# A change to a kernel

A Trainium2 kernel in raw Bass. Each change is traced through the code before it is run; then its result is given, and at the end why.

## The inputs

From the reference program:

~~~python
kernel_name = 'mk_audio_tower_d1_tok_audfeat512_r4_853c15'
~~~

The reference program's inputs, by name, type and shape:

~~~text
x: float32 [8, 64, 1000]
L0_tok_W1: float32 [202, 808]
L0_tok_b1: float32 [808]
L0_tok_W2: float32 [808, 128]
L0_tok_b2: float32 [128]
L0_attn_A: float32 [32, 32]
L0_attn_B: float32 [32, 128]
L0_attn_C: float32 [128, 32]
L0_attn_D: float32 [128]
L0_attn_log_dt: float32 [128]
L0_attn_W_out: float32 [128, 128]
L0_attn_b_out: float32 [128]
L0_ffn_Wuz: float32 [256, 128]
L0_ffn_buz: float32 [256]
L0_ffn_Wwz: float32 [256, 256]
L0_ffn_bwz: float32 [256]
L0_ffn_Wur: float32 [256, 128]
L0_ffn_bur: float32 [256]
L0_ffn_Wwr: float32 [256, 256]
L0_ffn_bwr: float32 [256]
L0_ffn_Wu: float32 [256, 128]
L0_ffn_bu: float32 [256]
L0_ffn_Ww: float32 [256, 256]
L0_ffn_bw: float32 [256]
L0_ffn_Wo: float32 [128, 256]
L0_ffn_bo: float32 [128]
~~~

## The kernel

This version passes the check below. Parts that the changes do not touch are left out, as marked.

~~~python
from contextlib import ExitStack
import concourse.bass as bass
from concourse import mybir
ALU = mybir.AluOpType
ACT = mybir.ActivationFunctionType
F32 = mybir.dt.float32
BF16 = mybir.dt.bfloat16
F16 = mybir.dt.float16
U32 = mybir.dt.uint32
AX = mybir.AxisListType.X
HALF_PI = 1.5707963267948966
TINY = 1e-30
# ... lines 13 to 26 stand in the diff
W_CLAMP = 60000.0
OUT_AT, NORM_AT, TRANSPOSE_AT, LOGIT_AT, GATES_AT = 2, 4, 5, 6, 7
LAST_ROWS_AT = 2
def audio_tower(nc, x, W1, b1, W2, b2, A, Bm, C, D, log_dt, W_out, b_out,
                Wuz, buz, Wwz, bwz, Wur, bur, Wwr, bwr, Wu, bu, Ww, bw, Wo, bo, dft, out):
    NB, NC, LEN = x.shape
    KP = dft.shape[0]
    PATCH = 2 * KP
    NS = LEN // PATCH
    NF = PATCH // 2 + 1
    T = NC * NS
    NT = T * NB
    HID = W1.shape[1]
    DM = W2.shape[1]
    N = A.shape[0]
    H = Wwz.shape[0]
    KH = H // 128
    CH = 16
    CT = CH * NB
    NCH = T // CH
    MC = -(-HID // 128)
    ML = HID - 128 * (MC - 1)
    NP = 4
# ... lines 50 to 52 left out
    QS = (-(-PT // CT) + 1) // 2, (PT // CT) // 2
    NG = 2 * NP
    GM = QS[0] * CT
    S0 = -(-NS // 2)
    assert CT == 128 and DM == 128 and KH == 2 and CP * NB == 128 and PT % CT == 0 and HT <= 512 and H == 256
    with ExitStack() as ctx:
# ... lines 59 to 78 left out
        expo_ln = sb("expo_ln", [128, QS[0]])
        W1_sb = sb("W1_sb", [NF, 2, HID])
        W2_sb = sb("W2_sb", [128, MC, DM])
# ... lines 82 to 88 left out
        ones_sq = sb("ones_sq", [N, N])
# ... lines 90 to 96 left out
        mv = sb("mv", [128, QS[0], 2])
        var_eps = sb("var_eps", [128, QS[0]])
        rstd = sb("rstd", [128, QS[0]])
# ... lines 100 to 105 left out
        C_sb = sb("C_sb", [DM, N])
        WCT = sb("WCT", [N, DM])
        Dcol = sb("Dcol", [DM, 1])
        A_sb = sb("A_sb", [N, N])
        AT = sb("AT", [N, N])
        B_sb = sb("B_sb", [N, DM])
        dtrow = sb("dtrow", [1, DM])
        dtsum = sb("dtsum", [1, 1])
        dtcol = sb("dtcol", [128, 1])
        negdt = sb("negdt", [128, 1])
        Mt = sb("Mt", [N, 2, N])
        sq = sb("sq", [N, N])
        sqsum = sb("sqsum", [N, 1])
        scale0 = sb("scale0", [N, 1])
        negMT = sb("negMT", [128, N])
        eye = sb("eye", [128, N])
        eye2 = sb("eye2", [128, N])
        XY = sb("XY", [128, 2, N])
        Dn = sb("Dn", [128, N])
        AbarT = sb("AbarT", [128, N])
        BbarT = sb("BbarT", [DM, N])
# ... lines 127 to 164 left out
        def bank(i, p=128, w=512):
            return ps[0:p, i, 0:w]
        def ps_patT(k, g, h):
            return bank(k + (4 if (g, h) == (0, 1) else 0), KP)
        def ps_re(g, h):
            return bank(6 if (g, h) == (0, 1) else 2, NF, HT)
        def ps_im(g, h):
            return bank(7 if (g, h) == (0, 1) else 3, NF, HT)
        ps_hid = [bank(4), bank(5)]
        ps_out, ps_row = bank(6), bank(7)
        ps_gate = [bank(4 + g, 128, SW) for g in range(3)]
        ps_s = [bank(0, N, CT // 2), bank(3, N, CT // 2)]
        ps_p = bank(2, 128, CT)
        ps_x = [bank(1, 128, CT), ps_p]
        ps_o = bank(7, 128, DM)
# ... lines 180 to 214 left out
        b_psum = sem("b_psum")
# ... lines 216 to 224 left out
        mv_done = sem("mv_done")
        ve_done = sem("ve_done")
        rstd_done = sem("rstd_done")
# ... lines 228 to 237 left out
        bar_done = sem("bar_done")
# ... lines 239 to 264 left out
        rh_lo_done = sem("rh_lo_done")
        zg_done = sem("zg_done")
        zh_done = sem("zh_done")
        hchunk_done = sem("hchunk_done")
        o_psum = sem("o_psum")
        logit_done = sem("logit_done")
        tanho_done = sem("tanho_done")
        sigo_done = sem("sigo_done")
        res_done = sem("res_done")
        out_dma = sem("out_dma")
        def tile(t, g):
            return t[:, PT * g:PT * (g + 1)]
        def half_of(t, h):
            return t[:, h * HT:(h + 1) * HT]
        def patches(h):
            s0, s1 = (0, S0) if h == 0 else (S0, NS)
            return s0, s1, slice(128 * s0, 128 * s1)
        def group(n):
            return PT * (n // 2) + (n % 2) * GM, QS[n % 2]
        def msize(m):
            return 128 if m < MC - 1 else ML
        def gate_cols(m):
# ... lines 287 to 302 stand in the diff
                        SLOTS[n, m, slot] = taken
                        taken += 1
# ... lines 305 to 311 stand in the diff
            return bank(b, N, N), bank(b, N, 2 * N)
        OUT_T = out.rearrange("b t d -> t b d")
        def scan(v, dst):
            return v.tensor_tensor_scan(out=dst, data0=coef[:].rearrange("p s i -> p (s i)"),
                                        data1=addend[:].rearrange("p s i -> p (s i)"), initial=0.0,
                                        op0=ALU.mult, op1=ALU.add)
        block = ctx.enter_context(nc.Block())
        @block.sync
        def _(sp):
            def load(g):
                sp.dma_start(x_sb[:, g, :], x[:, CP * g:CP * (g + 1), :]).then_inc(x_in[g], 16)
            load(0)
            sp.dma_start(dft_sb[:], dft).then_inc(dft_in, 16)
            load(1)
            sp.dma_start(B_sb[:], Bm).then_inc(ssm_in, 16)
            sp.dma_start(C_sb[:], C).then_inc(ssm_in, 16)
            sp.dma_start(Dcol[:], D.rearrange("(d a) -> d a", a=1)).then_inc(ssm_in, 16)
            sp.dma_start(Wout_sb[:], W_out).then_inc(ssm_in, 16)
            for i, v in enumerate((b2, b_out, bo)):
                sp.dma_start(vec_rows[:, i, :], v.rearrange("(a d) -> a d", a=1)).then_inc(ssm_in, 16)
            for g in range(2, NP):
                load(g)
            sp.dma_start(W1_sb[:], W1.rearrange("(k p) h -> p k h", p=NF)).then_inc(tok_in, 16)
            sp.dma_start(W2_sb[:, 0:MC - 1, :],
                         W2[0:128 * (MC - 1), :].rearrange("(m p) d -> p m d", p=128)).then_inc(tok_in, 16)
            sp.dma_start(W2_sb[0:ML, MC - 1, :], W2[128 * (MC - 1):HID, :]).then_inc(tok_in, 16)
# ... lines 338 to 348 left out
        def _(pool):
# ... lines 350 to 356 left out
            pool.memset(expo_ln[:], -0.5).then_inc(consts, 1)
            for z in (XY[:].rearrange("p a n -> p (a n)"), Dn[:], negMT[:], AbarT[:], states[:]):
# ... lines 359 to 366 left out
            pool.tensor_copy(eye[:], ident[:, 0:N]).then_inc(bf_ident, 1)
            pool.tensor_scalar(eye2[:], ident[:, 0:N], 2.0, None, ALU.mult).then_inc(bf_ident, 1)
            pool.dma_start(bias_rows[0:MC - 1, :],
                           b1[0:128 * (MC - 1)].rearrange("(m p) -> m p", p=128)).then_inc(rows_in, 16)
            pool.dma_start(bias_rows[MC - 1:MC, 0:ML],
                           b1[128 * (MC - 1):HID].rearrange("(m p) -> m p", m=1)).then_inc(rows_in, 16)
            for i, v in enumerate((bur, buz, bu, bwr, bwz, bw)):
                r = MC + KH * i
                pool.dma_start(bias_rows[r:r + KH, :],
                               v.rearrange("(m p) -> m p", p=128)).then_inc(rows_in, 16)
            def tangent(g):
                for h in range(2):
                    v = half_of(absim[:, g, :], h)
                    pool.wait_ge(rden_done, 2 * g + h + 1)
                    pool.wait_ge(absim_done, 2 * g + h + 1)
                    pool.tensor_tensor(v, v, half_of(rdenom, h), ALU.mult).then_inc(tang_done, 1)
            def fold(g):
                for h in range(2):
                    pool.wait_ge(atan_done, 2 * g + h + 1)
                    pool.tensor_tensor(half_of(neghalf[:, g, :], h), half_of(absim[:, g, :], h),
                                       half_of(neghalf[:, g, :], h), ALU.subtract).then_inc(fold_done, 1)
            def split_weights(g):
                src = wT[:, g, :]
                part = [w.rearrange("p k h -> p (k h)") for w in (w_first[:, g], w_rest[:, 0, g], w_rest[:, 1, g])]
                pool.wait_ge(wT_done, g + 1)
                pool.tensor_scalar(part[0], src, W_CLAMP, -W_CLAMP, ALU.min, ALU.max).then_inc(wp_done, 1)
                pool.wait_ge(wp_done, 4 * g + 1)
                pool.tensor_tensor(wres[:], src, part[0], ALU.subtract).then_inc(wp_done, 1)
                pool.wait_ge(wp_done, 4 * g + 2)
                pool.tensor_copy(part[1], wres[:]).then_inc(wp_done, 1)
                pool.wait_ge(wp_done, 4 * g + 3)
                pool.tensor_tensor(part[2], wres[:], part[1], ALU.subtract).then_inc(wp_done, 1)
# ... lines 399 to 414 stand in the diff
                src = gin[:, s0:s0 + CH // 2, g, :]
                part = [gparts[:, i, s0:s0 + CH // 2, g, :] for i in range(3)]
                pool.wait_ge(gin_done, 6 * c + 2 * g + 2)
                pool.sem_inc(pool_passed, 1)
                pool.tensor_copy(part[0], src).then_inc(gp_chain, 1)
                pool.wait_ge(gp_chain, base + 1)
                pool.tensor_tensor(gres[:], src, part[0], ALU.subtract).then_inc(gp_chain, 1)
                pool.wait_ge(gp_chain, base + 2)
                pool.sem_inc(pool_passed, 1)
                pool.tensor_copy(part[1], gres[:]).then_inc(gp_chain, 1)
                pool.wait_ge(gp_chain, base + 3)
                pool.tensor_tensor(part[2], gres[:], part[1], ALU.subtract).then_inc(gp_chain, 1)
            def post(c):
                pool.wait_ge(mv2_done, c + 1)
                pool.sem_inc(pool_passed, 1)
                pool.tensor_scalar(vare2[:], mv2[:, 1:2], EPS, None, ALU.add).then_inc(ve2_done, 1)
                pool.wait_ge(ve2_done, c + 1)
                pool.tensor_tensor(rstd2[:], vare2[:], expo_ln[:, 0:1], ALU.pow).then_inc(rstd2_done, 1)
                pool.tensor_copy(hres[:, bass.ds(c * DM, DM)], h2[:]).then_inc(h2_stored, 1)
            def copy_states(c, half):
                s0 = half * (CH // 2)
                pool.wait_ge(h_full, CH * c + s0 + CH // 2)
# ... lines 437 to 440 left out
            def result(c, first):
                pool.wait_ge(tanho_done, c + 1)
                pool.sem_inc(pool_passed, 1)
                pool.tensor_scalar(sig_o[:], tanh_o[:], 0.5, 0.5, ALU.mult, ALU.add).then_inc(sigo_done, 1)
# ... lines 445 to 448 left out
                pool.tensor_tensor(res[:], sig_o[:], hres[:, bass.ds(c * DM, DM)],
                                   ALU.add).then_inc(res_done, 1)
# ... lines 451 to 470 left out
            for n in range(1, NG):
# ... lines 472 to 474 left out
                if n == NG - 1:
# ... lines 476 to 479 left out
                if n == NG - 3:
                    split_weights(0)
                if n == NG - 2:
# ... lines 483 to 486 left out
            tok_head(NG - 1)
# ... lines 488 to 495 left out
        def _(act):
# ... lines 497 to 530 left out
            def newton(i):
                ps_nt, ps_nx = newton_bank(i)
                if i % 2 == 0:
                    act.wait_ge(nt_psum, i // 2 + 1)
                    a.activation(Dn[0:N, :], ps_nt, ACT.Copy).then_inc(dn_done, 1)
                else:
                    act.wait_ge(nx_psum, i // 2 + 1)
                    a.activation(XY[0:N].rearrange("p a n -> p (a n)"), ps_nx, ACT.Copy).then_inc(xy_done, 1)
            for h in range(2):
                copy_patches(0, h)
            act.wait_ge(dt_in, 16)
            a.activation(dtrow[:], dtrow[:], ACT.Exp).then_inc(su_act, 1)
            act.wait_ge(su_pe, 1)
            a.activation(dtcol[:], bank(3)[:, 0:1], ACT.Copy, scale=1.0 / DM).then_inc(su_act, 1)
            act.wait_ge(consts, 14)
            load_table(0, ACT.Sqrt)
            for h in range(2):
                abs_re(0, h)
                square_re(0, h)
                square_im(0, h)
                abs_im(0, h)
            newton(0)
            magnitude(0)
            newton(1)
            load_table(1, ACT.Arctan)
            newton(2)
            act.wait_ge(su_pe, 3)
            a.activation(WoutT[:], bank(5)[:, 0:128], ACT.Copy).then_inc(su_act, 1)
            a.activation(biasT[:], bank(4)[:, 0:32], ACT.Copy).then_inc(su_act, 1)
# ... lines 560 to 572 stand in the diff
                k1 = k % (CH // 2)
                a.activation(states[0:N, k * NB:(k + 1) * NB], ps_s[k // (CH // 2)][:, k1 * NB:(k1 + 1) * NB],
                             ACT.Tanh).then_inc(s_done, 1)
            def copy_weights(i):
                act.wait_ge(su_pe, 4 + i)
                if i < 3:
                    a.activation(wT[:, i, :], bank(WEIGHT_BANKS[i]), ACT.Copy,
                                 scale=W_SCALE * (0.5 if i == 2 else 1.0)).then_inc(wT_done, 1)
                elif i == 3:
                    a.activation(WuT[:, 0:4, :].rearrange("p a d -> p (a d)"), bank(WEIGHT_BANKS[3]), ACT.Copy,
                                 scale=G_SCALE).then_inc(wT_done, 1)
                else:
                    b = WEIGHT_BANKS[4]
                    a.activation(WuT[:, 4:6, :].rearrange("p a d -> p (a d)"), ps[:, b, 0:256], ACT.Copy,
                                 scale=G_SCALE)
                    a.activation(WoT[:].rearrange("p a d -> p (a d)"), ps[:, b, 256:512], ACT.Copy,
                                 scale=1.0 / H_SCALE).then_inc(wT_done, 1)
            def copy_xT(n):
                t0, nq = group(n)
                act.wait_ge(xT_psum, n + 1)
                a.activation(xlnT[:, t0:t0 + nq * CT], ps_row[:, 0:nq * CT], ACT.Copy).then_inc(xT_copied, 1)
            def copy_x2T(c):
                act.wait_ge(x2T_psum, c + 1)
                a.activation(x2T[:], ps_p, ACT.Copy).then_inc(x2T_done, 1)
            def copy_gin(c, i, first):
                g, m = i // KH, i % KH
                act.wait_ge(gx_psum, 3 * KH * c + i + 1)
                if not first and i == 0:
                    act.wait_ge(gp_chain, 24 * c)
                a.activation(gin[:, :, g, gate_cols(m)],
                             ps_x[i % 2].rearrange("p (t b) -> p t b", b=NB),
                             ACT.Identity, bias=gbias[:, i:i + 1]).then_inc(gin_done, 1)
            def serial(n, m, slot):
                if (n, m, slot) in SLOTS:
                    newton(SLOTS[n, m, slot])
                if (n, m, slot) in SCANS:
                    k = SCANS[n, m, slot]
                    ssm_tanh(k // CH, k % CH)
            for n in range(NG):
                nt = group(n)[1] * CT
                g = n // 2 + 1
                for m in range(MC):
                    p = MC * n + m
                    k = msize(m)
                    serial(n, m, 0)
# ... lines 618 to 625 stand in the diff
                            abs_re(g, 0)
                        if m == 2:
                            square_re(g, 0)
                            square_im(g, 0)
                            abs_im(g, 0)
                        if m == 3:
# ... lines 632 to 637 stand in the diff
                    if n % 2 == 1 and g < NP and m == ATAN_PIECE:
                        arctangent(g)
                    if n % 2 == 1 and g + 1 < NP and m in (4, 6):
# ... lines 641 to 656 stand in the diff
                    t = CH * c + j
                    act.wait_ge(r_psum, t + 1)
                    a.activation(tanh_r[:], ps_gate[0], ACT.Tanh, scale=0.5 / G_SCALE).then_inc(r_done, 1)
                    act.wait_ge(z_psum, t + 1)
                    a.activation(tanh_z[:], ps_gate[1], ACT.Tanh, scale=0.5 / G_SCALE).then_inc(z_done, 1)
                    if scan_2 and j < CH - 1:
                        ssm_tanh(c + 2, j + 1)
                    if scan_3 and j == CH - 1:
                        ssm_tanh(c + 3, 0)
                    act.wait_ge(c_psum, t + 1)
                    a.activation(addend[:, :, 0], ps_gate[2], ACT.Tanh, scale=1.0 / G_SCALE).then_inc(c_done, 1)
                    if not out_before and j == LAST_ROWS_AT + 1:
                        copy_xT(NG - 1)
                    if post_next and j == TRANSPOSE_AT + 1:
                        copy_x2T(c + 1)
                    if post_next and 0 <= j - GATES_AT - 1 < 3 * KH:
                        copy_gin(c + 1, j - GATES_AT - 1, False)
                    if out_before and j == LOGIT_AT + 1:
                        act.wait_ge(logit_done, c)
                        a.activation(tanh_o[:], logit[:], ACT.Tanh, scale=0.5).then_inc(tanho_done, 1)
            body(0, False, True, True, True)
            with act.Fori(1, NCH - 3) as c:
# ... lines 679 to 685 left out
        def _(dve):
            v = nc.vector
            def copy_patches(g, h):
# ... lines 689 to 692 left out
                v.tensor_scalar(patT[:, 1, cols], ps_patT(1, g, h)[:, 0:cols.stop - cols.start], 0.0, None,
                                ALU.add).then_inc(patT1_copied, 1)
            def read_spectra(g, h):
                cols = slice(h * HT, (h + 1) * HT)
                dve.wait_ge(spec_psum, 2 * g + h + 1)
                v.tensor_scalar(imag[:, g, cols], ps_im(g, h), 0.0, None, ALU.add).then_inc(im_read, 1)
                dve.wait_ge(absre_done, 2 * g + h + 1)
                v.tensor_scalar(neghalf[:, g, cols], ps_re(g, h), 0.0, HALF_PI, ALU.is_lt, ALU.mult).then_inc(re_read, 1)
            def add_power(g, h):
                dve.wait_ge(re2_im2, 4 * g + 2 * h + 2)
                v.scalar_tensor_tensor(out=half_of(power, h), in0=half_of(re2, h), scalar=TINY_POWER,
                                       in1=half_of(im2, h), op0=ALU.max, op1=ALU.add).then_inc(power_done, 1)
            def denominator(g):
                for h in range(2):
                    dve.wait_ge(mag_done, 2 * g + h + 1)
                    v.scalar_tensor_tensor(out=half_of(denom, h), in0=half_of(absre, h), scalar=TINY,
                                           in1=half_of(tile(magT, g), h), op0=ALU.max,
                                           op1=ALU.add).then_inc(den_done, 1)
# ... lines 711 to 735 left out
            v.tensor_scalar(negdt[:], dtcol[:], -0.5, None, ALU.mult).then_inc(su_dve, 1)
# ... lines 737 to 739 left out
            for i, src in enumerate((AT, A_sb)):
                v.scalar_tensor_tensor(out=Mt[:, i, :], in0=src[:], scalar=negdt[0:N, :], in1=eye[0:N, :],
                                       op0=ALU.mult, op1=ALU.add).then_inc(su_dve, 1)
            dve.wait_ge(su_dve, 6)
            v.tensor_tensor(sq[:], Mt[:, 0, :], Mt[:, 0, :], ALU.mult).then_inc(su_dve, 1)
            v.tensor_scalar(negMT[0:N, :], Mt[:, 0, :], -1.0, None, ALU.mult).then_inc(su_dve, 1)
# ... lines 746 to 750 left out
            v.reciprocal(scale0[:], bank(5)[0:N, 0:1]).then_inc(su_dve, 1)
            dve.wait_ge(su_dve, 10)
            v.tensor_scalar(XY[0:N].rearrange("p a n -> p (a n)"), Mt[:].rearrange("p a n -> p (a n)"),
                            scale0[:, 0:1], None, ALU.mult).then_inc(su_dve, 1)
# ... lines 755 to 761 left out
            v.tensor_tensor(bsum[:], biasT[:, MC:MC + 3 * KH], biasT[:, MC + 3 * KH:MC + 6 * KH],
                            ALU.add).then_inc(su_dve, 1)
            dve.wait_ge(su_dve, 12)
            v.tensor_scalar(gbias[:], bsum[:], G_SCALE, None, ALU.mult).then_inc(su_dve, 1)
            v.tensor_scalar(WDT[:], WoutT[:], Dcol[:, 0:1], None, ALU.mult).then_inc(su_dve, 1)
            dve.wait_ge(tok_in, 48)
            v.tensor_scalar(W1_sb[:, 1, :], W1_sb[:, 1, :], 2.0, None, ALU.mult).then_inc(su_dve, 1)
# ... lines 769 to 771 left out
            def residual(n):
                t0, nq = group(n)
                dve.wait_ge(y0_psum, n + 1)
                dve.wait_ge(h1b_done, n + 1)
                v.tensor_tensor(hres[:, t0:t0 + nq * DM], ps_row[:, 0:nq * DM],
                                h1b[:, 0:nq, :].rearrange("p q d -> p (q d)"), ALU.add).then_inc(y0_read, 1)
            def add_rows(n):
                nq = group(n)[1]
# ... lines 780 to 783 left out
                for q in range(nq):
                    last = v.tensor_tensor(h1[:, q, :], ps_out[:, q * DM:(q + 1) * DM], b2_bc[:], ALU.add)
                last.then_inc(out_read, 1)
            def moments(n):
                nq = group(n)[1]
                dve.wait_ge(out_read, n + 1)
                for q in range(nq):
# ... lines 791 to 793 left out
                for q in range(nq):
                    last = v.bn_aggr(mv[:, q, :], stats[:, q, :])
                last.then_inc(mv_done, 1)
            def norm(n):
                dve.wait_ge(rstd_done, n + 1)
                for q in range(group(n)[1]):
                    last = v.tensor_scalar(xln[:, q, :], h1[:, q, :], mv[:, q, 0:1], rstd[:, q:q + 1],
                                           ALU.subtract, ALU.mult)
                last.then_inc(xln_done, 1)
            def post_h2(c, first):
                dve.wait_ge(p_psum, c + 1)
                if not first:
                    dve.wait_ge(h2_stored, c)
                v.tensor_tensor(h2[:], ps_p, hres[:, bass.ds(c * DM, DM)], ALU.add).then_inc(h2_done, 1)
            def post_stats(c):
                dve.wait_ge(h2_done, c + 1)
                v.bn_stats(stats2[:], h2[:]).then_inc(st2_done, 1)
            def post_aggr(c):
                dve.wait_ge(st2_done, c + 1)
                dve.sem_inc(dve_passed, 1)
                v.bn_aggr(mv2[:], stats2[:]).then_inc(mv2_done, 1)
            def post_norm(c):
                dve.wait_ge(rstd2_done, c + 1)
                v.tensor_scalar(x2[:], h2[:], mv2[:, 0:1], rstd2[:, 0:1], ALU.subtract,
                                ALU.mult).then_inc(x2_done, 1)
            def discretize():
                dve.wait_ge(xy_done, NEWTON)
# ... lines 821 to 827 stand in the diff
                    post_norm(0)
                if n:
                    add_rows(n - 1)
                if n % 2 == 1 and g < NP:
                    invert(g, 1)
                if n:
                    moments(n - 1)
                    norm(n - 1)
                if n == SCAN_FROM[0]:
                    discretize()
                if n % 2 == 0 and g < NP:
                    read_spectra(g, 0)
                    add_power(g, 0)
                    read_spectra(g, 1)
                    add_power(g, 1)
                    denominator(g)
                    invert(g, 0)
                if n % 2 == 1 and g < NP:
                    sign(g)
                    if g + 1 < NP:
                        copy_patches(g + 1, 0)
                    angle(g)
                if n:
                    residual(n - 1)
                if n == NG - 2:
# ... lines 853 to 857 left out
            add_rows(NG - 1)
            def body(c, first, last):
                for j in range(CH):
# ... lines 861 to 863 left out
                    v.scalar_tensor_tensor(out=rh_hi[:], in0=tanh_r[:], scalar=1.0, in1=h_prev,
                                           op0=ALU.add, op1=ALU.mult).then_inc(rh_hi_done, 1)
                    v.scalar_tensor_tensor(out=rh[:], in0=tanh_r[:], scalar=1.0, in1=h_prev,
                                           op0=ALU.add, op1=ALU.mult).then_inc(rh_full, 1)
# ... lines 868 to 870 left out
                    v.tensor_scalar(zgate[:], tanh_z[:], 0.5, 0.5, ALU.mult, ALU.add).then_inc(zg_done, 1)
                    v.tensor_scalar(coef[:, :, 1], tanh_z[:], -0.5 * H_SCALE, 0.5 * H_SCALE, ALU.mult, ALU.add).then_inc(zh_done, 1)
                    dve.wait_ge(zg_done, t + 1)
                    v.tensor_tensor(addend[:, :, 1], zgate[:], h_prev, ALU.mult).then_inc(zh_done, 1)
# ... lines 875 to 885 left out
                    if first and j == 0:
                        moments(NG - 1)
                    if first and j == LAST_ROWS_AT - 1:
                        norm(NG - 1)
                    if first and j == LAST_ROWS_AT + 3:
                        residual(NG - 1)
# ... lines 892 to 899 left out
                    if not first and j == LOGIT_AT:
                        dve.wait_ge(o_psum, c)
                        v.tensor_tensor(logit[:], ps_o, bo_bc[:], ALU.add).then_inc(logit_done, 1)
# ... lines 903 to 907 left out
            v.tensor_tensor(logit[:], ps_o, bo_bc[:], ALU.add).then_inc(logit_done, 1)
        @block.tensor
        def _(pe):
            mm, tr = nc.tensor.matmul, nc.tensor.transpose
            def transposes(g, h):
                s0, s1, cols = patches(h)
                if h == 0:
                    pe.wait_ge(x_in[g], 16)
                if 2 * g + h > 1:
                    pe.wait_ge(patT0_copied, 2 * g + h)
                    pe.wait_ge(patT1_copied, 2 * g + h)
                for k in range(2):
                    for sg in range(s0, s1):
                        n0 = sg * PATCH + k * KP
                        last = tr(ps_patT(k, g, h)[:, (sg - s0) * 128:(sg - s0 + 1) * 128],
                                  x_sb[:, g, n0:n0 + KP], ident[:])
                last.then_inc(patT_psum, 1)
            def spectra(g, h):
# ... lines 926 to 934 left out
                for part, dst in ((0, ps_re(g, h)), (1, ps_im(g, h))):
                    for k in range(2):
                        v = patT[:, k, :].rearrange("p (s b c) -> p c s b", s=NS, b=NB)
                        last = mm(dst, dft_sb[:, k, part, :], v[:, h * (CP // 2):(h + 1) * (CP // 2)],
                                  start=k == 0, stop=k == 1)
                last.then_inc(spec_psum, 1)
            def wait_newton(i):
                pe.wait_ge(xy_done if i % 2 else dn_done, i // 2 + 1)
            def newton(i):
                ps_nt, ps_nx = newton_bank(i)
                if i:
                    wait_newton(i - 1)
                if i % 2 == 0:
                    mm(ps_nt, eye2[:], eye[:], start=True, stop=False)
                    mm(ps_nt, negMT[:], XY[:, 0, :], start=False, stop=True).then_inc(nt_psum, 1)
                else:
                    mm(ps_nx[:, 0:N], XY[:, 1, :], Dn[:], start=True, stop=True)
                    mm(ps_nx[:, N:2 * N], Dn[:], XY[:, 1, :], start=True, stop=True).then_inc(nx_psum, 1)
            pe.wait_ge(consts, 1)
            for h in range(2):
                transposes(0, h)
            pe.wait_ge(su_dve, 2)
            pe.wait_ge(consts, 14)
            mm(bank(3)[:, 0:1], ones_row[:], dtsum[:], start=True, stop=True).then_inc(su_pe, 1)
            spectra(0, 0)
            pe.wait_ge(su_dve, 9)
            mm(bank(5)[0:N, 0:1], ones_sq[:], sqsum[:], start=True, stop=True).then_inc(sq_psum, 1)
            spectra(0, 1)
            transposes(1, 0)
            pe.wait_ge(ssm_in, 16 * 7)
            pe.wait_ge(re_read, 1)
            mm(bank(2)[:, 0:3 * DM], ones_row[:], vec_rows[:].rearrange("p a d -> p (a d)"),
               start=True, stop=True).then_inc(su_pe, 1)
            pe.wait_ge(rows_in, 16 * 8)
            pe.wait_ge(su_dve, 11)
            tr(bank(4)[:, 0:32], bias_rows[:], ident[0:32, 0:32])
            tr(bank(5)[:, 0:128], Wout_sb[:], ident[:]).then_inc(su_pe, 1)
# ... lines 972 to 979 stand in the diff
                   stop=False, skip_group_check=True)
            def ssm_step(c, k, first=False):
                if not first:
                    pe.wait_ge(s_done, CH * c + k)
                k0, k1 = (k - 1) % CH, k % (CH // 2)
                mm(ps_s[k // (CH // 2)][:, k1 * NB:(k1 + 1) * NB], AbarT[:], states[:, k0 * NB:(k0 + 1) * NB],
                   start=False, stop=(k1 == CH // 2 - 1), skip_group_check=True).then_inc(s_psum, 1)
            def ssm_out(c, first):
                pe.wait_ge(s_done, CH * (c + 1))
                if not first:
                    pe.wait_ge(gin_done, 3 * KH * c)
                mm(ps_p, states[0:N, :], WCT[:], start=True, stop=True).then_inc(p_psum, 1)
            def transpose_x2(c):
                pe.wait_ge(x2_done, c + 1)
                tr(ps_p, x2[:], ident[:]).then_inc(x2T_psum, 1)
            def gate_inputs(c, i, first):
                if i == 0:
                    pe.wait_ge(x2T_done, c + 1)
                    if not first:
                        pe.wait_ge(gin_done, 3 * KH * c)
                if i >= 2:
                    pe.wait_ge(gin_done, 3 * KH * c + i - 1)
                mm(ps_x[i % 2], WuT[:, i, :], x2T[:], start=True, stop=True).then_inc(gx_psum, 1)
            def transpose_weights(i):
# ... lines 1004 to 1010 left out
                if i < 3:
                    for k in range(KH):
                        for m in range(KH):
                            last = tr(bank(b)[:, k * H + m * 128:k * H + (m + 1) * 128],
                                      wnat[:, i, m, k * 128:(k + 1) * 128], ident[:])
                elif i == 3:
                    for u in range(4):
                        last = tr(bank(b)[:, u * 128:(u + 1) * 128], wunat[:, u // 2, u % 2, :], ident[:])
                else:
                    for u in range(4, 6):
                        tr(bank(b)[:, (u - 4) * 128:(u - 3) * 128], wunat[:, u // 2, u % 2, :], ident[:])
                    for k in range(KH):
                        last = tr(bank(b)[:, 256 + k * 128:384 + k * 128], wonat[:, k * 128:(k + 1) * 128],
                                  ident[:])
                last.then_inc(su_pe, 1)
            def serial(n, m, slot):
                if (n, m, slot) in SLOTS:
                    i = SLOTS[n, m, slot]
                    if n % 2 and (m, slot) == (0, 0):
                        pe.wait_ge(re_read, min(n + 3, 2 * NP))
                    if n and n % 2 == 0 and (m, slot) == (0, 0):
                        pe.wait_ge(y0_read, n - 1)
                    newton(i)
                if (n, m, slot) in SCANS:
                    k = SCANS[n, m, slot]
                    if k == 0:
                        pe.wait_ge(bar_done, 2)
                        pe.wait_ge(wct_done, 1)
                        ssm_input(0, 0)
                        ssm_input(0, 1)
                    if k == CH:
                        pe.wait_ge(wT_done, 5)
                        ssm_out(0, True)
                        ssm_input(1, 0)
                        ssm_input(1, 1)
                    ssm_step(k // CH, k % CH, k == 0)
            def up(n, m, half):
                t0, nq = group(n)
                p = MC * n + m
                k = msize(m)
                feats = (magT, angT)[half]
                last = mm(ps_hid[p % 2][0:k, 0:nq * CT], W1_sb[:, half, m * 128:m * 128 + k],
                          feats[:, t0:t0 + nq * CT], start=half == 0, stop=half == 1)
                if half == 1:
                    last.then_inc(hid_psum, 1)
            def down(n, m):
                nq = group(n)[1]
                p = MC * n + m
# ... lines 1059 to 1062 left out
                for q in range(nq):
                    last = mm(ps_out[:, q * DM:(q + 1) * DM], hid[0:k, p % 2, q * 128:(q + 1) * 128],
                              W2_sb[0:k, m, :], start=(m == 0 and q == 0), stop=(m == MC - 1),
                              skip_group_check=True)
                if m == MC - 1:
                    last.then_inc(out_psum, 1)
            def transpose_x(n):
                pe.wait_ge(xln_done, n + 1)
                if n:
                    pe.wait_ge(y0_read, n)
                for q in range(group(n)[1]):
                    last = tr(ps_row[:, q * 128:(q + 1) * 128], xln[:, q, :], ident[:])
                last.then_inc(xT_psum, 1)
            def skip(n):
                t0, nq = group(n)
                pe.wait_ge(xT_copied, n + 1)
                for q in range(nq):
                    last = mm(ps_row[:, q * DM:(q + 1) * DM], xlnT[:, t0 + q * CT:t0 + (q + 1) * CT], WDT[:],
                              start=(q == 0), stop=(q == nq - 1), skip_group_check=True)
                last.then_inc(y0_psum, 1)
            pe.wait_ge(su_dve, 15)
            for n in range(NG):
                g = n // 2 + 1
                shared = n % 2 == 0 and n < NG - 2 and n > 0
                if n % 2 == 0:
# ... lines 1088 to 1094 stand in the diff
                    if n % 2 == 0 and g < NP and m in (0, 2):
# ... lines 1096 to 1108 stand in the diff
                    if n == NG - 1 and m in FIRST_GATES:
                        for i in FIRST_GATES[m]:
                            gate_inputs(0, i, True)
                    if n % 2 == 1 and g + 1 < NP and m in (3, 5):
# ... lines 1113 to 1126 stand in the diff
                if j % (CH // 2) == 0:
                    pe.wait_ge(gp_chain, 24 * c + 12 * (j // (CH // 2)) + 4 * g + 4)
                for i in range(3):
                    mm(ps_gate[g], ident_bf[:], gparts[:, i, j, g, :], start=(i == 0), stop=False,
                       skip_group_check=True)
            def recur_hi(g, state):
                for m in range(KH):
                    for k in range(KH):
                        for w in (w_first[:, g, k], w_rest[:, 0, g, k], w_rest[:, 1, g, k]):
                            mm(ps_gate[g][:, gate_cols(m)], w[:, m * 128:(m + 1) * 128],
                               state[:, k * NB:(k + 1) * NB], start=False, stop=False, skip_group_check=True)
            def recur_lo(g, state):
                for m in range(KH):
                    for k in range(KH):
                        last = mm(ps_gate[g][:, gate_cols(m)], w_first[:, g, k, m * 128:(m + 1) * 128],
                                  state[:, k * NB:(k + 1) * NB], start=False, stop=(m, k) == (KH - 1, KH - 1),
                                  skip_group_check=True)
                return last
            def output_product(c, k):
                if k == 0:
                    pe.wait_ge(hchunk_done, 2 * c + 2)
                last = mm(ps_o, hchunk[:, k].rearrange("p t b -> p (t b)"), WoT[:, k, :],
# ... lines 1149 to 1158 left out
            def body(c, out_before, post_next, scan_2, scan_3):
                for j in range(CH):
# ... lines 1161 to 1168 left out
                    if start_of_all:
                        pe.wait_ge(out_read, NG)
# ... lines 1171 to 1191 left out
                    if not out_before and j == LAST_ROWS_AT:
                        transpose_x(NG - 1)
                    if not out_before and j == LAST_ROWS_AT + 2:
                        skip(NG - 1)
# ... lines 1196 to 1246 left out
~~~

## The check

Each version is built for the chip and then run in the instruction-level simulator with its race detector on. The run must end, and the outputs must be finite and agree with the reference within bounds. A version can fail by a data race, a semaphore race, a deadlock, NaN or inf, wrong values, a read of memory that it has not written, or a refusal by the build. The simulator fills memory that was never written with NaN and refuses most reads of bytes that still belong to an earlier tile.

## Change 1, to the kernel above

~~~diff
--- before.py
+++ after.py
@@ -13,14 +13,13 @@
 TINY_POWER = 1e-34
 EPS = 1e-5
 NEWTON = 40
-EARLY = 16
-EARLY_ATAN = 10
-XT_PIECE, SKIP_PIECE = 4, 6
+EARLY = 9
+XT_PIECE, SKIP_PIECE = (4, 5), 6
 SQRT_PIECE, ATAN_PIECE = 4, 2
-SCAN_FROM = 5, 3
-WEIGHTS_AT = {(5, 3): 0, (5, 4): 1, (5, 5): 2, (5, 6): 3, (6, 0): 4}
+SCAN_FROM = 5, 4
+WEIGHTS_AT = {(5, 4): 0, (5, 5): 1, (5, 6): 2, (6, 0): 3, (6, 1): 4}
 WEIGHT_BANKS = (1, 2, 1, 2, 1)
-FIRST_GATES = {2: (0, 1), 4: (2, 3), 6: (4, 5)}
+FIRST_GATES = {1: (0,), 2: (1,), 3: (2,), 4: (3,), 5: (4, 5)}
 W_SCALE = 2.0 ** 8
 H_SCALE = 2.0 ** 14
 G_SCALE = W_SCALE * H_SCALE
@@ -287,16 +286,18 @@
             return slice(m * NB, (m + 1) * NB)
         HALVES = 2 * NEWTON
         def blocked(n, m, slot):
-            if n in (2, 4) and slot == 1 and m in (XT_PIECE, SKIP_PIECE):
+            if slot == 1 and (n % 2 or n >= NG - 2 or m not in (1, 2, 3)):
+                return True
+            if n in (2, 4) and slot == 2 and m in (XT_PIECE[0], SKIP_PIECE):
                 return True
             if n in (0, 2, 4) and (m, slot) == (SQRT_PIECE + 2, 0):
                 return True
-            return n in (1, 3, 5) and (m, slot) in ((ATAN_PIECE + 1, 1), (ATAN_PIECE + 2, 0))
+            return n in (1, 3, 5) and (m, slot) in ((ATAN_PIECE + 1, 2), (ATAN_PIECE + 2, 0))
         SLOTS, taken = {}, EARLY
         SCANS, scanned = {}, 0
         for n in range(NG):
             for m in range(MC):
-                for slot in range(2):
+                for slot in range(3):
                     if blocked(n, m, slot):
                         continue
                     if taken < HALVES:
@@ -305,7 +306,7 @@
                     if (n, m) >= SCAN_FROM and scanned < 2 * CH:
                         SCANS[n, m, slot] = scanned
                         scanned += 1
-        assert taken == HALVES and scanned == 2 * CH and (SCAN_FROM[0], SCAN_FROM[1] - 1, 1) not in SLOTS
+        assert taken == HALVES and scanned == 2 * CH and (SCAN_FROM[0], SCAN_FROM[1] - 1, 2) not in SLOTS
         def newton_bank(i):
             at = [key[0] for key, j in SLOTS.items() if j == i]
             b = 2 if at and (at[0] % 2) else 7
@@ -399,16 +400,16 @@
                 pool.wait_ge(wp_done, 4 * g + 4)
             def tok_head(n):
                 nq = group(n)[1]
+                pool.wait_ge(mv_done, n + 1)
+                pool.tensor_scalar(var_eps[:, 0:nq], mv[:, 0:nq, 1], EPS, None, ALU.add).then_inc(ve_done, 1)
+                pool.wait_ge(ve_done, n + 1)
+                pool.tensor_tensor(rstd[:, 0:nq], var_eps[:, 0:nq], expo_ln[:, 0:nq], ALU.pow).then_inc(rstd_done, 1)
                 if n:
                     pool.wait_ge(y0_read, n)
                 pool.wait_ge(out_read, n + 1)
                 for q in range(nq):
                     last = pool.tensor_tensor(h1b[:, q, :], h1[:, q, :], bout_bc[:], ALU.add)
                 last.then_inc(h1b_done, 1)
-                pool.wait_ge(mv_done, n + 1)
-                pool.tensor_scalar(var_eps[:, 0:nq], mv[:, 0:nq, 1], EPS, None, ALU.add).then_inc(ve_done, 1)
-                pool.wait_ge(ve_done, n + 1)
-                pool.tensor_tensor(rstd[:, 0:nq], var_eps[:, 0:nq], expo_ln[:, 0:nq], ALU.pow).then_inc(rstd_done, 1)
             def split(c, half, g):
                 s0 = half * (CH // 2)
                 base = 24 * c + 12 * half + 4 * g
@@ -560,13 +561,11 @@
             a.activation(b2_bc[:], bank(2)[:, 0:DM], ACT.Copy)
             a.activation(bout_bc[:], bank(2)[:, DM:2 * DM], ACT.Copy).then_inc(su_act, 1)
             a.activation(bo_bc[:], bank(2)[:, 2 * DM:3 * DM], ACT.Copy).then_inc(su_act, 1)
-            for i in range(3, EARLY_ATAN):
+            for i in range(3, EARLY):
                 newton(i)
             copy_patches(1, 0)
             arctangent(0)
             load_table(2, ACT.Gelu)
-            for i in range(EARLY_ATAN, EARLY):
-                newton(i)
             copy_patches(1, 1)
             def ssm_tanh(c, k):
                 act.wait_ge(s_psum, CH * c + k + 1)
@@ -618,8 +617,14 @@
                     act.wait_ge(hid_psum, p + 1)
                     a.activation(hid[0:k, p % 2, 0:nt], ps_hid[p % 2][0:k, 0:nt], ACT.Gelu,
                                  bias=biasT[0:k, m:m + 1]).then_inc(gelu_done, 1)
+                    if n == NG - 1 and m == 0:
+                        copy_x2T(0)
+                    if n == NG - 1 and m - 1 in FIRST_GATES:
+                        for i in FIRST_GATES[m - 1]:
+                            copy_gin(0, i, True)
                     serial(n, m, 1)
-                    if n and m == XT_PIECE:
+                    serial(n, m, 2)
+                    if n and m == XT_PIECE[n % 2]:
                         copy_xT(n - 1)
                     if n % 2 == 0 and g < NP:
                         if m == 1:
@@ -632,6 +637,7 @@
                             abs_re(g, 1)
                             square_re(g, 1)
                             square_im(g, 1)
+                        if m == SQRT_PIECE + 1:
                             abs_im(g, 1)
                         if m == SQRT_PIECE:
                             magnitude(g)
@@ -641,16 +647,9 @@
                         copy_patches(g + 1, m // 2 - 2)
                     if (n, m) in WEIGHTS_AT:
                         copy_weights(WEIGHTS_AT[n, m])
-                    if n == NG - 1 and m == 1:
-                        copy_x2T(0)
-                    if n == NG - 1 and m - 1 in FIRST_GATES:
-                        for i in FIRST_GATES[m - 1]:
-                            copy_gin(0, i, True)
                     if (n, m + 1) == SCAN_FROM:
                         act.wait_ge(c_w_psum, 1)
                         a.activation(WCT[:], bank(3)[0:N, 0:DM], ACT.Copy).then_inc(wct_done, 1)
-            for i in FIRST_GATES[MC - 1]:
-                copy_gin(0, i, True)
             ssm_tanh(2, 0)
             def body(c, out_before, post_next, scan_2, scan_3):
                 for j in range(CH):
@@ -821,7 +820,7 @@
                 v.scalar_tensor_tensor(out=AbarT[0:N, :], in0=XY[0:N, 1, :], scalar=2.0, in1=eye[0:N, :],
                                        op0=ALU.mult, op1=ALU.subtract).then_inc(bar_done, 1)
                 dve.wait_ge(b_psum, 1)
-                v.tensor_scalar(BbarT[:], bank(2)[:, 0:N], dtcol[:, 0:1], None, ALU.mult).then_inc(bar_done, 1)
+                v.tensor_scalar(BbarT[:], bank(0)[:, 0:N], dtcol[:, 0:1], None, ALU.mult).then_inc(bar_done, 1)
             for n in range(NG):
                 g = n // 2 + 1
                 if n == NG - 1:
@@ -972,8 +971,7 @@
             pe.wait_ge(im_read, 2)
             for i in range(EARLY):
                 newton(i)
-                if i == EARLY_ATAN:
-                    transposes(1, 1)
+            transposes(1, 1)
             pe.wait_ge(su_act, 6)
             def ssm_input(c, half):
                 mm(ps_s[half], BbarT[:], xlnT[:, bass.ds(c * CT + half * (CT // 2), CT // 2)], start=True,
@@ -1088,7 +1086,7 @@
                     pe.wait_ge(ang_done, n // 2 + 1)
                 for m in range(MC):
                     up(n, m, 0)
-                    if shared and m == XT_PIECE + 1:
+                    if shared and m == XT_PIECE[0] + 1:
                         pe.wait_ge(xT_copied, n)
                     serial(n, m, 0)
                     up(n, m, 1)
@@ -1096,13 +1094,13 @@
                         if m == 0 and n:
                             wait_newton(SLOTS[n, 0, 0] - 1)
                         spectra(g, m // 2)
-                    if n and m == XT_PIECE:
+                    if n and m == XT_PIECE[n % 2]:
                         if shared:
                             wait_newton(SLOTS[n, m, 0])
                         transpose_x(n - 1)
                     if n and m == SKIP_PIECE:
                         if shared:
-                            wait_newton(SLOTS[n, m - 1, 1])
+                            wait_newton(SLOTS[n, m - 1, 2])
                         skip(n - 1)
                     if n == NG - 1 and m == 0:
                         transpose_x2(0)
@@ -1113,14 +1111,15 @@
                         transposes(g + 1, (m - 3) // 2)
                     if (n, m + 1) in WEIGHTS_AT or (m == MC - 1 and (n + 1, 0) in WEIGHTS_AT):
                         transpose_weights(WEIGHTS_AT[(n, m + 1) if m < MC - 1 else (n + 1, 0)])
+                    serial(n, m, 1)
                     if m:
                         down(n, m - 1)
                     elif n:
                         down(n - 1, MC - 1)
-                    serial(n, m, 1)
+                    serial(n, m, 2)
                     if (n, m + 1) == SCAN_FROM:
                         pe.wait_ge(xy_done, NEWTON)
-                        mm(bank(2)[:, 0:N], B_sb[:], XY[0:N, 1, :], start=True, stop=True).then_inc(b_psum, 1)
+                        mm(bank(0)[:, 0:N], B_sb[:], XY[0:N, 1, :], start=True, stop=True).then_inc(b_psum, 1)
                         mm(bank(3)[0:N, 0:DM], C_sb[:], WoutT[:], start=True, stop=True).then_inc(c_w_psum, 1)
             down(NG - 1, MC - 1)
             def place_inputs(c, j, g):
~~~

### Trace

1. Hunks in order.
 - Constants: EARLY 16→9, EARLY_ATAN gone, XT_PIECE becomes (4, 5), scans start at (5,4), the five weights move one piece later, FIRST_GATES is spread over pieces 1–5.
 - `blocked` and the slot loop: three slots per piece.
 - Pool `tok_head`: rstd before h1b.
 - ACT prelude: fewer early Newton halves.
 - ACT pieces: copy_x2T and copy_gin move up, `serial(n, m, 2)` is new, abs_im(g,1) moves from m=3 to m=5, the trailing copy_gin loop goes.
 - DVE and PE: the B product moves from bank 2 to bank 0.
 - PE: transposes(1,1) runs after the early loop, slot 1 precedes `down`, slot 2 follows it.

2. Slot table. `FIRST_GATES[MC - 1]` with old keys 2, 4, 6 and SKIP_PIECE 6 give MC=7; NG=8; HALVES=80.
 - n=0 has 14+3-1=16 slots, n=2 and n=4 have 17-3=14, and n=1, 3, 5 have 14-2=12.
 - `taken` runs 9→25→37→51→63→77, then (5,0,0), (5,0,2), (5,1,0) reach 80.
 - Scans: n=5 offers (4,2), (5,0), (5,2), (6,0), (6,2), which is 5. n=6 offers 14 (19 in all), and n=7 takes 13, ending with k=31 at (7,6,0).
 - (5,3,2) is blocked. The assert holds.

3. Early phase. PE runs newton 0..8, then transposes(1,1), which waits for patT0_copied and patT1_copied of 3. ACT does newton 3..8 and then copy_patches(1,0), so it needs nothing later from PE. The matching DVE lines are left out. PE's first slot, newton(9), waits dn_done ≥ 5, given by ACT's newton(8). The chain continues unbroken.

4. Newton order inside a piece. PE does slot 0, up half 1, slot 1, down, slot 2. ACT does slot 0, gelu, slots 1 and 2. For slot 1, PE needs only ACT's slot 0, which precedes gelu. For slot 2 it needs ACT's slot 1, behind a gelu whose hid_psum is already issued. There is no cycle.

5. Could bank 7, shared by Newton and ps_row at n=2 and 4, be overwritten?
 - At m=4 PE does `wait_newton(SLOTS[n, m, 0])`, then transpose_x. Slots (4,1) and (4,2) are blocked.
 - At m=5 `pe.wait_ge(xT_copied, n)` precedes slot 0.
 - skip at m=6 waits on SLOTS[n,5,2], which exists and is the last half, since (6,0), (6,1) and (6,2) are blocked.
 - The next bank-7 half, at (4,0,0), waits y0_read 3.
 Each handover has its wait.

6. Bank 2 in odd n. (n,0,0) exists and waits re_read min(n+3, 8): 4, 6, 8. Returning to spectra, `wait_newton(SLOTS[n, 0, 0] - 1)` names the last odd-n half, because slots are numbered consecutively.

7. B product in bank 0.
 - Earlier users are the k=0 patches, last transposes(3,1) at n=3. spectra(3,·) at n=4 reads all of patT, so it has to wait for those copies; those wait lines are left out.
 - PE writes bank 0 at the end of (5,3) after `pe.wait_ge(xy_done, NEWTON)`; ACT's newton 79 at (5,1,0) gives 40.
 - DVE reads `bank(0)[:, 0:N]` and raises bar_done to 2. The next writer, ssm_input(0,0) at (5,4,2), has `pe.wait_ge(bar_done, 2)`.
 - Writer and reader both changed bank.
 Bank 2 is thereby free for weight 1 at PE (5,4): its last Newton half was evacuated by xy_done 40.

8. Does DVE stuck in discretize block PE before (5,3)? Behind it stand sign(3), angle(3) and residual(4). PE up to (5,3) needs out_read 5 and xln of earlier groups; transpose_x(4) comes at (5,5). ACT's arctangent(3) needs invert(3,1), which DVE does before moments(4). No deadlock arises here.

9. Weights: transposed at PE (5,3), (5,4), (5,5), (5,6), (6,0), where (5,6) uses the `(n + 1, 0)` branch. ACT copies each one piece later. Scan k=16 falls at (6,5,2) and waits wT_done 5, so bank 2 is drained before ssm_out. ACT's tanh for k=15 is at (6,5,0).

10. `tok_head` reorder. Formerly rstd_done also implied that Pool had finished reading h1. Can add_rows(n+1) now overwrite h1 under that read? DVE runs residual(n), which waits `h1b_done, n + 1`, before add_rows(n+1) in the next trip; residual(6) likewise precedes add_rows(7). So h1 is covered. rstd: pow(n) follows mv_done n+1, and moments(n) comes after norm(n-1) on DVE, whose queue the Trainium skill describes as strict FIFO. h1b still follows y0_read n.

11. abs_im(g,1) now follows magnitude(g). mag_done therefore no longer implies that imag was read. Its own text is left out. Pool's tangent waits `absim_done`, so absim stays ordered. Should sign(g) touch imag, it runs after add_rows(n) in DVE's trip n+1. That needs out_psum from down(n,6), hence gelu(n,6), which ACT issues after abs_im at (n,5). No ACT work at m=4 needs tangent(g).

12. Gates at n=7.
 - PE (7,0) transposes x2 into bank 2 after x2_done. ACT copies it at (7,0), before its slot 2, and PE has already issued that transpose.
 - i=0 at (7,1) goes to bank 1, already drained by wT_done 5; i=1 at (7,2) goes to bank 2 after x2T_done.
 - i=2 waits gin_done 1 and i=3 waits 2, given by ACT at (7,2) and (7,3).
 - At (7,5), i=4 waits 3 (ACT (7,4)) and i=5 waits 4 (ACT (7,5), after gelu(7,5)). up(7,5,1) was issued earlier, and hid's slot needs down(7,3), issued at (7,4).
 - ACT at m=6 copies i=4 and i=5, so the removed trailing loop loses nothing: copies stay in order, six in all.

13. XT for odd n: transpose at (n,5), ACT copy at (n,5), and skip at (n,6) waits xT_copied. At n=7, transpose_x(6) waits xln_done 7 and y0_read 6, both earlier DVE work.

14. Weighing: the riskiest new access is the B product in bank 0, closed by `pe.wait_ge(bar_done, 2)`; next is the rstd/h1b swap, closed by residual's h1b_done wait. No printed line yields a cycle, a missing wait or an illegal operand. What remains rests on left-out lines: the waits in spectra and transpose_weights, and the text of abs_im. The forecast is a pass.

Verdict before the run: it passes the check (chance of passing: 83 in 100).

### Result

The version passed the check.

## Why change 1 passed

A near version deadlocked:

~~~text
DeadlockException: Deadlock detected!
simulate(): machine quiescent with 23 timeline(s) still parked — deadlock:
  core 0 I-137: parked on SemWait { wait: SyncWait { sync_type: semaphore, id: 120, ant_name: Some("rden_done"), wait_mode: sem_ge_imm, wait_value: Some(3), wait_reg: None }, receive_overhead_ns: 8 }
  core 0 I-1991: parked on SemWait { wait: SyncWait { sync_type: semaphore, id: 115, ant_name: Some("patT_psum"), wait_mode: sem_ge_imm, wait_value: Some(4), wait_reg: None }, receive_overhead_ns: 7 }
[cut]
~~~

From that version to this one:

~~~diff
--- before.py
+++ after.py
@@ -15,5 +15,4 @@
 NEWTON = 40
 EARLY = 9
-EARLY_ATAN = 9
 XT_PIECE, SKIP_PIECE = (4, 5), 6
 SQRT_PIECE, ATAN_PIECE = 4, 2
@@ -563,11 +562,9 @@
             a.activation(bout_bc[:], bank(2)[:, DM:2 * DM], ACT.Copy).then_inc(su_act, 1)
             a.activation(bo_bc[:], bank(2)[:, 2 * DM:3 * DM], ACT.Copy).then_inc(su_act, 1)
-            for i in range(3, EARLY_ATAN):
+            for i in range(3, EARLY):
                 newton(i)
             copy_patches(1, 0)
             arctangent(0)
             load_table(2, ACT.Gelu)
-            for i in range(EARLY_ATAN, EARLY):
-                newton(i)
             copy_patches(1, 1)
             def ssm_tanh(c, k):
@@ -975,6 +972,5 @@
             for i in range(EARLY):
                 newton(i)
-                if i == EARLY_ATAN:
-                    transposes(1, 1)
+            transposes(1, 1)
             pe.wait_ge(su_act, 6)
             def ssm_input(c, half):
~~~

The easiest place to break is `transposes(1, 1)`. The change lowers `EARLY` to 9, and the base kernel issued that call inside the PE loop at `if i == EARLY_ATAN:`. The passing version issues it unconditionally after `for i in range(EARLY):`, so `last.then_inc(patT_psum, 1)` brings patT_psum to its fourth increment.

The near version had `EARLY = 9` and `EARLY_ATAN = 9`. Its loop runs i = 0 to 8, so `if i == EARLY_ATAN:` never holds and the call is never issued. patT_psum then stops at 3, from (0,0), (0,1) and (1,0). The message shows I-1991 parked on patT_psum at 4; likely this is `copy_patches(1, 1)`, whose wait line is left out. I-137, parked on rden_done at 3, fits Pool's `tangent(1)` with h = 0, starved downstream. In the base, 10 < 16, so the branch fired.

The ACT loops differ only in form: `range(EARLY_ATAN, EARLY)` was empty and `range(3, 9)` is the same.

The rule, from code and message, is that a `wait_ge` passes only if enough increments are issued. The other moves hold too: `pe.wait_ge(bar_done, 2)` guards bank 0, and `dve.wait_ge(h1b_done, n + 1)` guards h1.

The trace in hindsight. Step 3 decided it: it places transposes(1,1) after newton 0..8, but it does not say that this call supplies the fourth patT_psum increment, the very thing the near version lost. Recounting confirms step 2 (9→25→37→51→63→77→80 halves; scans 5 + 14 + 13 = 32), k = 16 at (6,5,2) in step 9, and the gin_done waits 1 to 4 in step 12. Steps 3, 7 and 11 leaned on left-out lines: the DVE patch copies, the waits in spectra, and the text of abs_im and sign. In the simulator the pass settles those doubts; the order on a chip was not run.

To carry over. When a loop bound is lowered, check every call inside the loop guarded by an equality on the index: if the index no longer reaches that value, the call and its semaphore increment disappear while the waiter remains.
